# A change to a kernel

A Trainium2 kernel in Tile for eight cores. Each change is traced through the code before it is run; then its result is given, and at the end why.

## The inputs

From the reference program:

~~~python
kernel_name = 'mk_conv_attn_hybrid_d2_conv_nchw128_043e4c'
def setup_float32(seed: int = 0):
    np.random.seed(seed)
    _w = jnp.asarray
    def _rec_inputs():
        import jax
        import jax.numpy as jnp
        _gk = jax.random.key(0)
        x = -0.0005207 + 1.001 * jax.random.normal(jax.random.fold_in(_gk, 1), (4, 128, 64, 64), jnp.float32)
        return x
    x = _rec_inputs()
    def _L0_conv_setup():
        import jax, jax.numpy as jnp
        import numpy as np
        B, C, H, W = (4, 128, 64, 64)
        CQ = C // 2
        key = jax.random.key(0)
        ks = jax.random.split(key, 7)
        std = float(np.sqrt(2.0 / C))
        return {'x': jax.random.normal(ks[0], (B, C, H, W), dtype=jnp.float32), 'Wq': jax.random.normal(ks[1], (CQ, C), dtype=jnp.float32) * std, 'bq': jnp.zeros((CQ,), dtype=jnp.float32), 'Wk': jax.random.normal(ks[2], (CQ, C), dtype=jnp.float32) * std, 'bk': jnp.zeros((CQ,), dtype=jnp.float32), 'Wv': jax.random.normal(ks[3], (C, C), dtype=jnp.float32) * std, 'bv': jnp.zeros((C,), dtype=jnp.float32)}
    _L0_conv_all = _L0_conv_setup()
    _L0_conv_in = {k: v for k, v in _L0_conv_all.items() if k in ('Wq', 'bq', 'Wk', 'bk', 'Wv', 'bv', )}
    del _L0_conv_all
    def _L1_attn_setup():
        import jax, jax.numpy as jnp
        import numpy as np
        B, T, C = (4, 4096, 128)
        key = jax.random.key(0)
        k1, k2, k3, k4 = jax.random.split(key, 4)
        x = jax.random.normal(k1, (B, T, C), dtype=jnp.float32)
        s = 1.0 / np.sqrt(C)
        Wq = jax.random.normal(k2, (C, C), dtype=jnp.float32) * s
        Wk = jax.random.normal(k3, (C, C), dtype=jnp.float32) * s
        Wv = jax.random.normal(k4, (C, C), dtype=jnp.float32) * s
        return {'x': x, 'Wq': Wq, 'Wk': Wk, 'Wv': Wv}
    _L1_attn_all = _L1_attn_setup()
    _L1_attn_in = {k: v for k, v in _L1_attn_all.items() if k in ('Wq', 'Wk', 'Wv', )}
    del _L1_attn_all
    def _L1_ffn_setup():
        import jax, jax.numpy as jnp
        import numpy as np
        BN_EPS = 1e-05
        key = jax.random.key(0)
        k1, k2, k3 = jax.random.split(key, 3)
        B, T, I, H = (64, 2048, 128, 128)
        x = jax.random.normal(k1, (B, T, I), dtype=jnp.float32)
        W = jax.random.normal(k2, (H, I), dtype=jnp.float32) * (1.0 / np.sqrt(I))
        V = jnp.linalg.qr(jax.random.normal(k3, (H, H), dtype=jnp.float32))[0]
        gamma = jnp.ones((H,), dtype=jnp.float32)
        beta = jnp.zeros((H,), dtype=jnp.float32)
        return {'x': x, 'W': W, 'V': V, 'gamma': gamma, 'beta': beta}
    _L1_ffn_all = _L1_ffn_setup()
    _L1_ffn_in = {k: v for k, v in _L1_ffn_all.items() if k in ('W', 'V', 'gamma', 'beta', )}
    del _L1_ffn_all
    return {
        "x": x,
        "L0_conv_Wq": _L0_conv_in["Wq"],
        "L0_conv_bq": _L0_conv_in["bq"],
        "L0_conv_Wk": _L0_conv_in["Wk"],
        "L0_conv_bk": _L0_conv_in["bk"],
        "L0_conv_Wv": _L0_conv_in["Wv"],
        "L0_conv_bv": _L0_conv_in["bv"],
        "L1_attn_Wq": _L1_attn_in["Wq"],
        "L1_attn_Wk": _L1_attn_in["Wk"],
        "L1_attn_Wv": _L1_attn_in["Wv"],
        "L1_ffn_W": _L1_ffn_in["W"],
        "L1_ffn_V": _L1_ffn_in["V"],
        "L1_ffn_gamma": _L1_ffn_in["gamma"],
        "L1_ffn_beta": _L1_ffn_in["beta"],
    }
def setup_inputs():
    return {k: jnp.asarray(v).astype(jnp.bfloat16) for k, v in setup_float32(0).items()}
~~~

## The kernel

This version passes the check below. Parts that the changes do not touch are left out, as marked.

~~~python
from contextlib import ExitStack
import ml_dtypes
import numpy as np
from concourse import bass, mybir
from concourse.libnrt import PhysicalAddress, get_dma_mask_from_physical, logical_to_physical_core_id
BF = mybir.dt.bfloat16
F32 = mybir.dt.float32
ALU = mybir.AluOpType
ACTF = mybir.ActivationFunctionType
AX = mybir.AxisListType
POOL = mybir.EngineType.Pool
GROUPS = [list(range(8))]
NEG = -30000.0
LOK, HIK = 1e-29, 1e30
VBOUND = 1.1
BOUNDC = 32.0
SHIFT = 36.0
CFACT = 1.9
NDVE = 6
PE, ACT, DVE = mybir.EngineType.PE, mybir.EngineType.Activation, mybir.EngineType.DVE
SCALE1 = float(1.0 / np.sqrt(128.0))
def input_shard_spec():
    return {}
def _route(arm, rank):
    logical = arm.logical - arm.logical % 8 + rank
    phys = logical_to_physical_core_id(logical, arm.node_id_4, trn_type="TRN2")
    pa = PhysicalAddress.from_phys(phys)
    return pa, get_dma_mask_from_physical(int(arm) % 128, phys)
def kernel(tc, ins, outs):
    nc = tc.nc
    out = outs[0]
    V, S, T, G = nc.vector, nc.scalar, nc.tensor, nc.gpsimd
# ... lines 33 to 48 left out
    with ExitStack() as es:
        cst = es.enter_context(tc.sbuf_pool(name="cst", bufs=1))
        wk_stack = es.enter_context(ExitStack())
        wk = wk_stack.enter_context(tc.sbuf_pool(name="wk", bufs=4))
        pk_pool = wk_stack.enter_context(tc.sbuf_pool(name="pk", bufs=1))
        ps_stack = es.enter_context(ExitStack())
        psS = ps_stack.enter_context(tc.psum_pool(name="psS", bufs=1))
# ... lines 56 to 58 left out
        def rotate(pool, shape, dt, name, tag, n):
            turn[tag] = turn.get(tag, -1) + 1
            return pool.tile(shape, dt, name=name, tag=f"{tag}{turn[tag] % n}")
        warm = cst.tile([128, 2], F32, name="warm")
        V.memset(warm[:], 0.0)
        S.activation(warm[:, 1:2], warm[:, 0:1], ACTF.Exp)
        xq = [cst.tile([128, 1024], BF, name=f"xq{i}") for i in range(4)]
        xs = [xq[i // 2][:, (i % 2) * 512:(i % 2) * 512 + 512] for i in range(8)]
        xv = ins["x"].rearrange("b c h w -> b c (h w)").rearrange("b c (s q t) -> b c s q t", q=2, t=256)
        for i in range(4):
            eng, par, bat = (nc.sync, par_sp, bat_sp) if i % 2 == 0 else (nc.scalar, par_act, bat_act)
            src = xv[bass.ds(bat, 1), :, 4 * (i % 2):4 * (i % 2) + 4, bass.ds(par if i < 2 else 1 - par, 1), :]
            eng.dma_start(out=xq[i][:].rearrange("c (s t) -> c s t", t=256), in_=src.rearrange("o c s q t -> c (o s q) t"))
        cb = cst.tile([128, 384], BF, name="cb_s")
        cf = cst.tile([128, 260], F32, name="cf_s")
        ca = cst.tile([128, 128], F32, name="ca_s")
        pcs = cst.tile([128, 2], F32, name="pc_s")
        wqk = cst.tile([128, 128], BF, name="wqk")
# ... lines 77 to 86 left out
        for i, n in enumerate(["L0_conv_Wv", "L1_attn_Wq", "L1_attn_Wk", "L1_attn_Wv", "L1_ffn_W", "L1_ffn_V"]):
            wnat[n] = cst.tile([128, 128], BF, name="n_" + n)
        G.dma_start(out=wnat["L0_conv_Wv"][:], in_=ins["L0_conv_Wv"][:, :])
        vecs = cst.tile([128, 4], BF, name="vecs")
# ... lines 91 to 93 left out
        bvrow = cst.tile([1, 128], BF, name="bvrow")
# ... lines 95 to 99 left out
        q0 = [cst.tile([128, 256], BF, name=f"q0_{w}") for w in range(8)]
        ksub = cst.tile([64, 256], BF, name="ksub")
        qsub = cst.tile([64, 128], BF, name="qsub")
        negc = cst.tile([128, 1], F32, name="negc")
        mxb = cst.tile([128, 1], BF, name="mxb")
        k0 = [cst.tile([128, 256], BF, name=f"k0_{i}") for i in range(8)]
        v0 = [cst.tile([128, 4, 132], BF, name=f"v0_{i}") for i in range(8)]
        xT = [cst.tile([128, 4, 128], F32, name=f"xT{w}") for w in range(4)]
        t1 = [cst.tile([128, 4, 128], F32, name=f"t1_{w}") for w in range(4)]
        xl = [[cst.tile([128, 1024], BF, name=f"xl{o}_{w}") for w in range(4)] for o in range(2)]
        vm = [cst.tile([128, 512], BF, name=f"vm{w}") for w in range(4)]
        qp = [cst.tile([128, 512], BF, name=f"qp{w}") for w in range(4)]
        x2 = [cst.tile([128, 2, 264], BF, name=f"x2_{w}") for w in range(4)]
        t2T = [cst.tile([128, 512], F32, name=f"t2T{w}") for w in range(4)]
        tails = cst.tile([128, 64], BF, name="tails")
        rtail = cst.tile([128, 72], BF, name="rtail")
        lsum = cst.tile([128, 33], F32, name="lsum")
        wst = cst.tile([128, 8, 6], F32, name="wst")
        stS = cst.tile([4, 128], F32, name="stS")
        stR = cst.tile([32, 128], F32, name="stR")
        res = [cst.tile([128, 512], BF, name=f"res{w}") for w in range(4)]
        allo = [cst.tile([128, 8, 512], BF, name=f"allo{w}") for w in range(4)]
        mhalf = cst.tile([128, 4], F32, name="mhalf")
        onef = cst.tile([1, 128], F32, name="onef")
        gbb = cst.tile([128, 128], F32, name="gbb")
        vbb = cst.tile([128, 128], F32, name="vbb")
        amat = cst.tile([128, 128], BF, name="amat")
        wv1 = cst.tile([128, 129], BF, name="wv1")
        wfs = cst.tile([128, 128], F32, name="wfs")
        wfT = cst.tile([128, 128], BF, name="wfT")
        vT4 = cst.tile([128, 128], BF, name="vT4")
        vrow = cst.tile([128, 1], F32, name="vrow")
        g5 = cst.tile([128, 2], F32, name="g5")
        st4 = cst.tile([128, 4], F32, name="st4")
        wkT = cst.tile([128, 192], BF, name="wkT")
# ... lines 135 to 144 left out
        def rstd(out_ap, var_ap, n):
            t = wk.tile([128, n], F32, name="vpe", tag=f"vpe{n}")
            tv = t[:].unsqueeze(2) if len(var_ap.shape) == 3 else t[:]
            mh = mhalf[:, 0:n].unsqueeze(2) if len(var_ap.shape) == 3 else mhalf[:, 0:n]
            V.tensor_scalar(tv, var_ap, 1e-5, None, ALU.add)
            G.tensor_tensor(out_ap, tv, mh, ALU.pow)
        def pe_T(src_ap, dt=BF, ident=None, shape=(128, 128)):
            t = rotate(psM, [shape[1], shape[0]], dt, "mT", "m", 2)
            T.transpose(t[:], src_ap, identb if ident is None else ident)
            return t
        head = ExitStack()
        head.enter_context(tc.manual_schedule(engines={PE, ACT, DVE}))
        gst = cst.tile([128, NDVE, 6], F32, name="gst")
        sa = cst.tile([128, 2, 8 - NDVE], F32, name="sa")
        junk = cst.tile([128, 512], BF, name="junk")
        for n, i in enumerate([0, 1, 4, 5, 6, 7]):
            V.bn_stats(gst[:, n, :], xs[i])
        for n, i in enumerate([2, 3]):
            S.activation(junk[:], xs[i], ACTF.Copy, accum_out=sa[:, 0:1, n])
            S.activation(junk[:], xs[i], ACTF.Square, accum_out=sa[:, 1:2, n])
        tq = pe_T(wqk[:])
        wqTf = cst.tile([128, 128], F32, name="wqTf")
        wkTf = cst.tile([128, 64], F32, name="wkTf")
        wvTf = cst.tile([128, 128], F32, name="wvTf")
# ... lines 169 to 172 left out
        def heat(t, n):
            for _ in range(n):
                T.matmul(t, lhsT=identb, rhs=cb[:], start=True, stop=True)
        ht = psO.tile([128, 512], F32, name="heat", tag="O1")
        heat(ht[:, 0:384], 7)
        gmv = cst.tile([128, 4], F32, name="gmv")
# ... lines 179 to 182 left out
        vecf = cst.tile([128, 4], F32, name="vecf")
        G.tensor_copy(vecf[:], vecs[:])
        pg = rotate(psM, [128, 2], F32, "pg", "m", 2)
        T.matmul(pg[:], lhsT=grpd, rhs=gmv[:, 0:2], start=True, stop=True)
        heat(ht[:, 0:384], 7)
        gna = cst.tile([128, 4], F32, name="gna")
        gg = cst.tile([128, 2], F32, name="gg")
# ... lines 190 to 194 left out
        wqT = cst.tile([128, 128], BF, name="wqT")
        wvT = cst.tile([128, 128], BF, name="wvT")
# ... lines 197 to 201 left out
        qb = cst.tile([128, 1], F32, name="qb")
        def q_proj(w, eng=None):
            p = rotate(psM, [128, 256], F32, "pq", "m", 2)
            T.matmul(p[:], lhsT=wqT[:], rhs=xs[w // 2][:, (w % 2) * 256:(w % 2) * 256 + 256], start=True, stop=True)
            if eng is S:
                S.activation(q0[w][:], p[:], ACTF.Identity, bias=qb[:])
            else:
                V.tensor_scalar(q0[w][:], p[:], qb[:], None, ALU.add)
        def k_proj(i, eng=None):
            p = rotate(psM, [128, 256], F32, "pk", "m", 2)
            xi = xs[i].rearrange("c (a r t) -> c a r t", r=2, t=128)
            for r in range(2):
                T.matmul(p[:].rearrange("c (a t) -> c a t", t=128), lhsT=wkT[:, 64 * r:64 * r + 128], rhs=xi[:, :, r, :], start=r == 0, stop=r == 1)
            if eng is S:
                S.copy(k0[i][:], p[:])
            else:
                V.tensor_copy(k0[i][:], p[:])
        def v_proj(i, eng=None):
            p = rotate(psM, [128, 4, 128], F32, "pv", "m", 2)
            for j in range(4):
                T.matmul(p[:, j, :], lhsT=xs[i][:, j * 128:(j + 1) * 128], rhs=wvT[:], start=(j == 0), stop=(j == 3))
            if eng is S:
                S.copy(v0[i][:, :, 0:128], p[:])
            else:
                V.tensor_copy(v0[i][:, :, 0:128], p[:])
        def x_T(w):
            p = rotate(psM, [128, 4, 128], F32, "pxT", "m", 2)
            for j in range(4):
                T.matmul(p[:, j, :], lhsT=xs[w][:, j * 128:(j + 1) * 128], rhs=identb, start=(j == 0), stop=(j == 3))
            V.tensor_tensor(xT[w][:], p[:], vbb[:, None, :].to_broadcast([128, 4, 128]), ALU.add)
        p = rotate(psS, [128, 2, 512], F32, "pks", "S", 2)
        for i in range(8):
            T.matmul(p[:, 0, i * 32:(i + 1) * 32], lhsT=wkT[:, 0:128], rhs=xs[i][:, 0:512:16], start=(i == 0), stop=(i == 7))
        V.tensor_copy(ksub[:], p[0:64, 0, 0:256])
        for i in range(4):
            T.matmul(p[:, 1, i * 32:(i + 1) * 32], lhsT=wqT[:], rhs=xs[i][:, 0:512:16], start=(i == 0), stop=False)
        T.matmul(p[:, 1, 128:129], lhsT=wqTf[:], rhs=gb, start=False, stop=True)
        V.tensor_tensor(qb[:], p[:, 1, 128:129], vecf[:, 0:1], ALU.add)
        V.tensor_scalar(qsub[:], p[0:64, 1, 0:128], qb[0:64, :], None, ALU.add)
        q_proj(0, S)
        k_proj(0, S)
        v_proj(0, S)
        p = psO.tile([128, 512], F32, name="pmx", tag="O0")
        T.matmul(p[:, 0:256], lhsT=qsub[:], rhs=ksub[:], start=True, stop=True)
        V.tensor_reduce(mxb[:], p[:, 0:256], AX.X, ALU.max)
        k_proj(1, S)
        p = psO.tile([128, 512], F32, name="pnc", tag="O1")
        T.matmul(p[:, 0:1], lhsT=ones_b, rhs=mxb[:], start=True, stop=True)
        V.tensor_scalar(negc[:], p[:, 0:1], -CFACT / 128.0, None, ALU.mult)
        v_proj(1)
        k_proj(2)
        v_proj(2)
        k_proj(3)
        head.close()
        def prep_bias():
            G.tensor_scalar(gbb[:], gbb[:], gb, None, ALU.mult)
            bvf = cst.tile([1, 128], F32, name="bvf")
            G.tensor_copy(bvf[:], bvrow[:])
            pvb = rotate(psM, [128, 128], F32, "pvb", "m", 2)
            T.matmul(pvb[:], lhsT=gbb[:], rhs=wvTf[:], start=True, stop=False)
            T.matmul(pvb[:], lhsT=onef[:], rhs=bvf[:], start=False, stop=True)
            V.tensor_copy(vbb[:], pvb[:])
        def prep_attn():
            sh = {}
            for n in ["L1_attn_Wq", "L1_attn_Wk", "L1_attn_Wv"]:
                f = wk.tile([128, 1], F32, name="c0", tag="c0")
                V.tensor_copy(f[:], wnat[n][:, 0:1])
                sh[n] = cst.tile([128, 128], BF, name="sh_" + n)
                V.tensor_scalar(sh[n][:], wnat[n][:], f[:], None, ALU.subtract)
            pA = rotate(psM, [128, 128], F32, "pA", "m", 2)
            T.matmul(pA[:], lhsT=sh["L1_attn_Wq"][:], rhs=sh["L1_attn_Wk"][:], start=True, stop=True)
            V.tensor_scalar(amat[:], pA[:], SCALE1, None, ALU.mult)
            t = pe_T(sh["L1_attn_Wv"][:])
            V.tensor_copy(wv1[:, 0:128], t[:])
        def prep_ffn():
            f = wk.tile([128, 1], F32, name="c0", tag="c0")
            V.tensor_copy(f[:], wnat["L1_ffn_W"][:, 0:1])
            V.tensor_scalar(wfs[:], wnat["L1_ffn_W"][:], f[:], None, ALU.subtract)
            wfb = cst.tile([128, 128], BF, name="wfb")
            V.tensor_copy(wfb[:], wfs[:])
            t = pe_T(wfb[:])
            V.tensor_copy(wfT[:], t[:])
            t = pe_T(wnat["L1_ffn_V"][:])
            V.tensor_scalar(vT4[:], t[:], 0.25, None, ALU.mult)
            vT = cst.tile([128, 128], BF, name="vT")
            V.tensor_copy(vT[:], t[:])
            V.tensor_reduce(vrow[:], wnat["L1_ffn_V"][:], AX.X, ALU.add)
            pG = rotate(psM, [128, 128], F32, "pG", "m", 2)
            T.matmul(pG[:], lhsT=vT[:], rhs=vT[:], start=True, stop=True)
            V.tensor_reduce(lsum[:, 32:33], pG[:], AX.X, ALU.add, apply_absolute_value=True)
            V.tensor_scalar(g5[:, 0:1], vecf[:, 1:2], 0.5, None, ALU.mult)
            V.tensor_scalar(g5[:, 1:2], vecf[:, 2:3], 0.5, None, ALU.mult)
            V.scalar_tensor_tensor(g5[:, 1:2], vrow[:], 0.25, g5[:, 1:2], ALU.mult, ALU.add)
        cc = es.enter_context(tc.collective(
            replica_groups=GROUPS,
            shared_outs=[xl[1][w][:] for w in range(4)] + [rtail[:], stR[:]] + [allo[w][:] for w in range(4)],
            sems=10,
        ))
        sem_x, sem_t, sem_s, sem_o = cc.sems[0:4], cc.sems[4], cc.sems[5], cc.sems[6:10]
        def l0_qk(w, g):
            s = rotate(psS, [128, 2, 512], F32, "S", "S", 2)
            p = rotate(pk_pool, [128, 2, 512], BF, "P", "P", 5)
            m, n = 2, 256
            for a in range(m):
                for r in range(2):
                    kt = 2 * (m * g + a) + r
                    T.matmul(s[:, r, a * n:(a + 1) * n], lhsT=k0[kt // 4][64 * r:64 * r + 64, (kt % 4) // 2 * 128:(kt % 4) // 2 * 128 + 128],
                             rhs=q0[w][64 * r:64 * r + 64, :], start=a == 0, stop=a == m - 1)
            S.activation(p[:, :, 0:m * n], s[:, :, 0:m * n], ACTF.Exp, bias=negc[:])
            return p
        def l0_pv(w, g, p, o):
            m, n = 2, 2
            for a in range(m):
                for r in range(2):
                    kt = 2 * (m * g + a) + r
                    for j in range(n):
                        for h in range(2):
                            T.matmul(o[h][:, j * 129:(j + 1) * 129], lhsT=p[64 * h:64 * h + 64, r, (a * n + j) * 128:(a * n + j + 1) * 128],
                                     rhs=v0[kt // 4][64 * h:64 * h + 64, kt % 4, 0:129], start=(kt == 0 and j == 0), stop=(kt == 31 and j == n - 1))
        def l0_epi_a(lw, o):
            n = 2
            sb = wk.tile([128, 2, 129], F32, name="osb", tag="osb", bufs=2)
            sbf = sb[:].rearrange("c j f -> c (j f)")[:, 0:n * 129]
            with tc.high_priority():
                V.tensor_copy(sbf, o[0][:, 0:n * 129])
                V.tensor_tensor(sbf, sbf, o[1][:, 0:n * 129], ALU.add)
            V.tensor_copy(lsum[:, 2 * lw:2 * lw + n].unsqueeze(2), sb[:, 0:n, 128:129])
            rl = wk.tile([128, 2], F32, name="rl", tag="rl")
            V.reciprocal(rl[:, 0:n], lsum[:, 2 * lw:2 * lw + n])
            mv = wk.tile([128, 2, 2], F32, name="lmv", tag="lmv")
            for j in range(n):
                b = 2 * lw + j
                tt = t1[b // 4][:, b % 4, :]
                V.scalar_tensor_tensor(tt, sb[:, j, 0:128], rl[:, j:j + 1], xT[b // 4][:, b % 4, :], ALU.mult, ALU.add)
                st = wk.tile([128, 6], F32, name="lst", tag="lst")
                V.bn_stats(st[:], tt)
                V.bn_aggr(mv[:, j, :], st[:])
            rs = wk.tile([128, 2], F32, name="lrs", tag="lrs")
            rstd(rs[:, 0:n].unsqueeze(2), mv[:, 0:n, 1:2], n)
            for j in range(n):
                b = 2 * lw + j
                me = xl[0][b // 4]
                V.tensor_scalar(me[:, (b % 4) * 128:(b % 4 + 1) * 128], t1[b // 4][:, b % 4, :], mv[:, j, 0:1], rs[:, j:j + 1], ALU.subtract, ALU.mult)
                G.memset(me[:, (b % 4) * 128:(b % 4) * 128 + 1], 1.0)
        def l0_epi_b(w):
            me = xl[0][w]
            t = rotate(psM, [128, 512], BF, "mT4", "m", 2)
            for j in range(4):
                T.transpose(t[:, j * 128:(j + 1) * 128], me[:, j * 128:(j + 1) * 128], identb)
            V.tensor_copy(me[:, 512:1024], t[:])
            for arm in tc.SwitchCoreId([POOL], n=128):
                pa, mask = _route(arm, arm.logical % 8 ^ 1)
                cc.remote_dma(xl[1][w][:], me[:], remote_sem=sem_x[w], pid=pa.pnc, routing_id=pa.rid, dma_engine_mask=mask)
        def l1_vm(w):
            cc.wait_inc(sem_x[w], 16, acquire=[xl[1][w][:]])
            V.tensor_scalar(vm[w][:], xl[1][w][:, 0:512], pcs[:, 0:1], None, ALU.mult)
        def l1_q(w):
            p = rotate(psM, [128, 512], F32, "pq1", "m", 2)
            T.matmul(p[:], lhsT=amat[:], rhs=xl[0][w][:, 512:1024], start=True, stop=True)
            V.tensor_copy(qp[w][:], p[:])
            sq = wk.tile([128, 512], BF, name="sq", tag="sq")
            V.tensor_tensor(sq[:], qp[w][:], qp[w][:], ALU.mult)
            return sq
        def l1_qb(w, sq):
            p = rotate(psM, [128, 512], F32, "pn", "m", 2)
            T.matmul(p[:], lhsT=ones_b, rhs=sq[:], start=True, stop=True)
            V.tensor_scalar(qp[w][0:1, :], p[0:1, :], -64.0 / BOUNDC, SHIFT - 0.5 * BOUNDC, ALU.mult, ALU.add)
        def l1_units(b):
            u = [[(0, 2 * b, 0, "tri"), (1, 2 * b, 0, "par"), (1, 2 * b + 1, 0, "par"), (0, 2 * b + 1, 128, "tri")]]
            for i in range(b):
                u.append([(0, 2 * i, 0, None), (1, 2 * i, 0, None), (0, 2 * i + 1, 0, None), (1, 2 * i + 1, 0, None)])
            return u
        def l1_qk(b, unit):
            w, c = b // 2, (b % 2) * 256
            s = rotate(psS, [128, 1024], F32, "S1", "S", 2)
            p = rotate(pk_pool, [128, 1536], BF, "P1", "P1", 4)
            for h, (who, kt, c0, mask) in enumerate(unit):
                kx = xl[who][kt // 4][:, 512 + (kt % 4) * 128:512 + (kt % 4 + 1) * 128]
                n = 256 - c0
                T.matmul(s[:, h * 256:h * 256 + n], lhsT=kx, rhs=qp[w][:, c + c0:c + 256], start=h % 2 == 0, stop=h % 2 == 1)
            n = 896 if unit[0][3] else 1024
            S.activation(p[:, 0:n], s[:, 0:n], ACTF.Exp)
            if unit[0][3]:
                d = p[:].rearrange("c (a f) -> c a f", f=768)[:, :, 0:128]
                V.tensor_tensor(d, d, tris[:, None, :].to_broadcast([128, 2, 128]), ALU.mult)
            return p
        def l1_pv(unit, p, u, first, last):
            for h, (who, kt, c0, mask) in enumerate(unit):
                src = vm[kt // 4] if mask == "par" else xl[who][kt // 4]
                vx = src[:, (kt % 4) * 128:(kt % 4 + 1) * 128]
                T.matmul(u[:, c0:256], lhsT=vx, rhs=p[:, h * 256:h * 256 + 256 - c0], start=first and h == 0, stop=last and h == 3)
        def l1_epi_a(b, u):
            w, c = b // 2, 2 * (b % 2)
            us = wk.tile([128, 256], BF, name="us", tag="us")
            V.tensor_copy(us[:], u[:])
            return us
        def l1_epi_b(b, us):
            w, c = b // 2, 2 * (b % 2)
            x2n = wk.tile([128, 2, 128], BF, name="x2n", tag="x2n")
            t2 = wk.tile([128, 2, 128], F32, name="t2", tag="t2")
            t2b = wk.tile([128, 2, 128], BF, name="t2b", tag="t2b")
            rl = wk.tile([128, 2], F32, name="rl", tag="rl")
            mv = wk.tile([128, 2, 2], F32, name="lmv2", tag="lmv2")
            o = rotate(psM, [128, 2, 256], F32, "po1", "m", 2)
            for j in range(2):
                T.matmul(o[:, j, 0:129], lhsT=us[:, j * 128:(j + 1) * 128], rhs=wv1[:], start=j == 0, stop=j == 1)
            ls = lsum[:, 16 + 2 * b:18 + 2 * b]
            V.tensor_copy(ls.unsqueeze(2), o[:, :, 128:129])
            V.reciprocal(rl[:], ls)
            for j in range(2):
                V.scalar_tensor_tensor(t2[:, j, :], o[:, j, 0:128], rl[:, j:j + 1], t1[w][:, c + j, :], ALU.mult, ALU.add)
                st = wk.tile([128, 6], F32, name="lst", tag="lst")
                V.bn_stats(st[:], t2[:, j, :])
                V.bn_aggr(mv[:, j, :], st[:])
            rs = wk.tile([128, 2], F32, name="lrs2", tag="lrs2")
            rstd(rs[:].unsqueeze(2), mv[:, :, 1:2], 2)
            for j in range(2):
                V.tensor_scalar(x2n[:, j, :], t2[:, j, :], mv[:, j, 0:1], rs[:, j:j + 1], ALU.subtract, ALU.mult)
            V.memset(x2n[:, :, 0:1], -1.0)
            G.tensor_copy(t2b[:], t2[:])
            return x2n, t2b
        def l1_epi_c(b, x2n, t2b):
            w, hb = b // 2, b % 2
            t = rotate(psM, [128, 256], BF, "mT2", "m", 2)
            for j in range(2):
                T.transpose(t[:, j * 128:(j + 1) * 128], x2n[:, j, :], identb)
            V.tensor_copy(x2[w][:, hb, 8:264], t[:])
            G.tensor_copy(tails[:, 8 * b:8 * b + 8], x2[w][:, hb, 256:264])
            p = rotate(psM, [128, 256], F32, "pwx", "m", 2)
            T.matmul(p[:], lhsT=wfT[:], rhs=x2[w][:, hb, 8:264], start=True, stop=True)
            V.bn_stats(wst[:, b, :], p[:])
        def l1_epi_d(b, t2b):
            w, hb = b // 2, b % 2
            t = rotate(psM, [128, 256], BF, "mT2", "m", 2)
            for j in range(2):
                T.transpose(t[:, j * 128:(j + 1) * 128], t2b[:, j, :], identb)
            V.tensor_scalar(t2T[w][:, hb * 256:hb * 256 + 256], t[:], 0.5, None, ALU.add)
        prog = [(0, w, g) for w in range(8) for g in range(8)]
        for b in [4, 0, 5, 1, 3, 2, 7, 6]:
            us = l1_units(b)
            prog += [(1, b, (u, i == 0, i == len(us) - 1)) for i, u in enumerate(us)]
        def do_qk(item):
            layer, w, g = item
            return l0_qk(w, g) if layer == 0 else l1_qk(w, g[0])
        later = {}
        def defer(i, fn):
            later.setdefault(i, []).append(fn)
        for i in range(3, 8):
            if i < 7:
                defer(i - 3, lambda i=i: k_proj(i + 1))
            defer(i - 3, lambda i=i: v_proj(i))
        defer(5, prep_bias)
        defer(6, lambda: x_T(0))
        for w in range(1, 4):
            defer(16 * w - 4, lambda w=w: x_T(w))
        defer(3, lambda: q_proj(1))
        for w in range(2, 8):
            defer(8 * w - 6, lambda w=w: q_proj(w))
        defer(11, prep_attn)
        defer(34, prep_ffn)
        for w, at in enumerate([16, 32, 48, 64]):
            defer(at + 4, lambda w=w: l0_epi_b(w))
            box = {}
            defer(at + 6, lambda w=w, box=box: box.update(sq=l1_q(w)))
            defer(at + 8, lambda w=w, box=box: l1_qb(w, box["sq"]))
            defer(at + 12, lambda w=w: l1_vm(w))
        region = es.enter_context(ExitStack())
        acc = None
        nu = 0
        first = es.enter_context(ExitStack())
        first.enter_context(tc.manual_schedule(engines={PE}))
        n = len(prog)
        pend = [do_qk(prog[0]), do_qk(prog[1])]
        for i, item in enumerate(prog):
            layer, w, g = item
            if i + 2 < n:
                pend.append(do_qk(prog[i + 2]))
            p = pend.pop(0)
            if layer == 0:
                last = g == 7
                if g == 0:
                    acc = [psO.tile([128, 512], F32, name=f"O{b}", tag=f"O{b}") for b in range(2)]
                l0_pv(w, g, p, acc)
                if last:
                    l0_epi_a(w, acc)
            else:
                unit, first, last = g
                if first:
                    nu += 1
                    acc = psO.tile([128, 256], F32, name="U", tag=f"O{nu % 2}")
                l1_pv(unit, p, acc, first, last)
                if last:
                    box = {}
                    us = l1_epi_a(w, acc)
                    defer(i + 1, lambda b=w, us=us, box=box: box.update(r=l1_epi_b(b, us)))
                    defer(i + 4, lambda b=w, box=box: l1_epi_c(b, *box["r"]))
                    defer(i + 5 if w != 6 else n + 9, lambda b=w, box=box: l1_epi_d(b, box["r"][1]))
            for fn in later.pop(i, []):
                fn()
            if i == 7:
                first.close()
        tail = es.enter_context(ExitStack())
        tail.enter_context(tc.manual_schedule(engines={PE}))
        hot = rotate(psS, [128, 2, 512], F32, "hot", "S", 2)[:, 0, 0:384]
        for i in sorted(k for k in later if k < n + 9):
            for fn in later.pop(i):
                fn()
            if i == n + 3:
                heat(hot, 3)
        region.close()
        ok = cst.tile([128, 33], F32, name="ok")
        ok2 = cst.tile([128, 33], F32, name="ok2")
        wmv = cst.tile([128, 2], F32, name="wmv")
        V.bn_aggr(wmv[:], wst[:])
        V.tensor_copy(st4[:, 0:1], wmv[:, 0:1])
        V.scalar_tensor_tensor(st4[:, 1:2], wmv[:, 0:1], wmv[:, 0:1], wmv[:, 1:2], ALU.mult, ALU.add)
        V.tensor_scalar(ok[:, 0:32], lsum[:, 0:32], LOK, None, ALU.is_ge)
        V.tensor_scalar(ok2[:, 0:32], lsum[:, 0:32], HIK, None, ALU.is_le)
        V.tensor_tensor(ok[:, 0:32], ok[:, 0:32], ok2[:, 0:32], ALU.mult)
        V.tensor_scalar(ok[:, 32:33], lsum[:, 32:33], VBOUND, None, ALU.is_le)
        V.tensor_reduce(st4[:, 2:3], ok[:], AX.X, ALU.add)
        t = pe_T(st4[:], F32, identf, (128, 4))
        V.tensor_copy(stS[:], t[:])
        inc = cc.remote_dma_broadcast_einops(stR[:], stS[:], remote_sem=sem_s, repeat="R p f -> S (R p) f")
        cc.wait_inc(sem_s, inc, acquire=[stR[:]])
        for arm in tc.SwitchCoreId([POOL], n=128):
            r = arm.logical % 8
            pa, mask = _route(arm, r ^ 1)
            dst, src = (rtail[:, 0:64], tails[:, 0:64]) if r % 2 == 0 else (rtail[:, 8:64], tails[:, 0:56])
            cc.remote_dma(dst, src, remote_sem=sem_t, pid=pa.pnc, routing_id=pa.rid, dma_engine_mask=mask)
        cc.wait_inc(sem_t, 16, acquire=[rtail[:]])
        for fn in later.pop(n + 9):
            fn()
        heat(hot, 4)
        t = rotate(psM, [128, 4], F32, "mst2", "m", 2)
        T.matmul(t[:], lhsT=stR[:], rhs=sels, start=True, stop=True)
        bn = cst.tile([128, 8], F32, name="bn")
        V.tensor_copy(bn[:, 0:4], t[:])
        V.scalar_tensor_tensor(bn[:, 4:5], bn[:, 0:1], bn[:, 0:1], bn[:, 1:2], ALU.mult, ALU.subtract)
        V.tensor_scalar(bn[:, 4:5], bn[:, 4:5], -1.0, 1e-5, ALU.mult, ALU.add)
        G.tensor_tensor(bn[:, 5:6], bn[:, 4:5], mhalf[:, 0:1], ALU.pow)
        V.tensor_tensor(bn[:, 6:7], bn[:, 5:6], g5[:, 0:1], ALU.mult)
        wff = cst.tile([128, 128], BF, name="wff")
        V.tensor_scalar(wff[:, 1:128], wfs[:, 1:128], bn[:, 6:7], None, ALU.mult)
        V.scalar_tensor_tensor(wff[:, 0:1], bn[:, 0:1], bn[:, 6:7], g5[:, 1:2], ALU.mult, ALU.subtract)
        heat(hot, 7)
        t = pe_T(wff[:])
        heat(hot, 2)
        wT2 = cst.tile([128, 128], BF, name="wT2")
        V.tensor_copy(wT2[:], t[:])
        for w in range(4):
            V.tensor_copy(x2[w][:, :, 0:8], rtail[:, 16 * w:16 * w + 16].rearrange("c (s t) -> c s t", s=2))
        lzb = cst.tile([128, 1], BF, name="lzb")
        V.tensor_copy(lzb[:], pcs[:, 1:2])
        cnt_f = cst.tile([128, 1], F32, name="cnt_f")
        V.tensor_scalar(cnt_f[:], bn[:, 2:3], 32.9, None, ALU.is_lt)
        onec = cst.tile([128, 1], F32, name="onec")
        V.memset(onec[:], 1.0)
        t = rotate(psM, [1, 1], F32, "pbad", "m", 2)
        T.matmul(t[:], lhsT=cnt_f[:], rhs=onec[:], start=True, stop=True)
        bad_i = cst.tile([1, 1], mybir.dt.int32, name="bad_i")
        V.tensor_copy(bad_i[:], t[:])
# ... lines 564 to 566 left out
        def gather(w):
            av = allo[w][:].rearrange("c (b q) (s t) -> c b q s t", q=2, t=256)
            for arm in tc.SwitchCoreId([POOL, mybir.EngineType.SP], n=128):
                r = arm.logical % 8
                if r:
                    pa, mask = _route(arm, 0)
                    cc.remote_dma(allo[w][:, r, :], res[w][:], remote_sem=sem_o[w], pid=pa.pnc, routing_id=pa.rid, dma_engine_mask=mask)
                else:
                    cnt = sum(bin(_route_from(arm, i)).count("1") for i in range(1, 8))
                    nc.sync.dma_start(out=ov[:, 0, 2 * w:2 * w + 2, 0, :], in_=res[w][:].rearrange("c (s t) -> c s t", t=256))
# ... lines 577 to 584 left out
        def w_part(w, tau):
            zt = rotate(psZ, [128, 512], F32, f"z{w}", f"z{w}", 2)
            z[w][tau % 2] = zt
            T.matmul(zt[:, 0:128].rearrange("c (s l) -> c s l", s=2), lhsT=wT2[:],
                     rhs=x2[w][:, :, 8 + tau:8 + tau + 253:4], start=True, stop=tau == -8)
            if w == 0 and tau in (-5, -1):
                lane = 1 if tau == -5 else 0
                T.matmul(zt[:, lane:lane + 1], lhsT=ones_b, rhs=lzb[:], start=False, stop=False)
        order = es.enter_context(ExitStack())
        order.enter_context(tc.manual_schedule(engines={PE, ACT}))
        for ws in [(0, 1, 2, 3)]:
            for w in ws:
                w_part(w, -8)
            for tau in range(-8, 4):
                for w in ws:
# ... lines 600 to 602 left out
                    un = wk.tile([128, 128], BF, name="u", tag=f"u{w}")
# ... lines 604 to 617 left out
def _route_from(arm, rank):
    phys = logical_to_physical_core_id(arm.logical - arm.logical % 8 + rank, arm.node_id_4, trn_type="TRN2")
    return get_dma_mask_from_physical(phys, int(arm) % 128)
def _exact(tc, ins, out, wnat, vecf, bvrow, grps, identb, identf, mhalf, bufs):
    nc = tc.nc
    V, S, T, G = nc.vector, nc.scalar, nc.tensor, nc.gpsimd
    X, Q, K, VT = bufs
    iota_d = nc.inline_tensor(np.tile(np.arange(512, dtype=np.float32), (128, 1)), "fb_iota")
    thr_d = nc.inline_tensor((np.arange(128)[:, None] - 512.0 * np.arange(8)[None, :]).astype(np.float32), "fb_thr")
    t1_d = nc.dram_tensor("fb_t1", [128, 4096], F32)
    xh_d = nc.dram_tensor("fb_xh", [128, 4096], BF)
    x2_d = nc.dram_tensor("fb_x2", [128, 4 * 4096], BF)
    t2_d = nc.dram_tensor("fb_t2", [128, 4 * 4096], F32)
    ws_d = nc.dram_tensor("fb_ws", [128, 4 * 48], F32)
    xin = ins["x"].rearrange("b c h w -> b c (h w)")
    with tc.sbuf_pool(name="fbc", bufs=1) as c, tc.sbuf_pool(name="fbw", bufs=1) as w, tc.psum_pool(name="fbp", bufs=1) as pp:
        Ss = c.tile([128, 4096], F32, name="fS")
        P = c.tile([128, 4096], BF, name="fP")
        iota = c.tile([128, 512], F32, name="fiota")
        thr = c.tile([128, 8], F32, name="fthr")
        nc.sync.dma_start(out=iota[:], in_=iota_d[:, :])
        wT = {}
        for i, n in enumerate(["L0_conv_Wq", "L0_conv_Wk", "L0_conv_Wv", "L1_attn_Wq", "L1_attn_Wk", "L1_attn_Wv"]):
            r = 64 if i < 2 else 128
            src = c.tile([r, 128], BF, name=f"fw{i}")
            nc.sync.dma_start(out=src[:], in_=ins[n][:, :])
            p = pp.tile([128, r], BF, name="fpt", tag="t")
            T.transpose(p[:], src[:], identb[0:r, 0:r])
            wT[n] = c.tile([128, r], F32, name=f"fwT{i}")
            V.tensor_copy(wT[n][:], p[:])
        p = pp.tile([128, 128], BF, name="fpt", tag="t")
        T.transpose(p[:], wnat["L1_ffn_W"][:], identb)
        wfF = c.tile([128, 128], BF, name="fwfF")
        V.tensor_copy(wfF[:], p[:])
        bk = c.tile([64, 1], BF, name="fbk")
        nc.sync.dma_start(out=bk[:], in_=ins["L0_conv_bk"][:].rearrange("(p o) -> p o", o=1))
        onef = c.tile([1, 128], F32, name="fone")
        V.memset(onef[:], 1.0)
        bvf = c.tile([1, 128], F32, name="fbv")
        V.tensor_copy(bvf[:], bvrow[:])
        bqk = c.tile([64, 2], F32, name="fbqk")
        V.tensor_copy(bqk[:, 0:1], vecf[0:64, 0:1])
        V.tensor_copy(bqk[:, 1:2], bk[:])
        wb = [c.tile([128, 128], BF, name=f"fwb{i}") for i in range(3)]
        ab = c.tile([128, 2], F32, name="fab")
        bias = c.tile([128, 2], F32, name="fbias")
        vrow = c.tile([128, 128], F32, name="fvrow")
        def rsq(dst, var, eps):
            t = w.tile([128, 1], F32, name="fv", tag="fv")
            V.tensor_scalar(t[:], var, eps, None, ALU.add)
            G.tensor_tensor(dst, t[:], mhalf[:, 0:1], ALU.pow)
        def project(n, r, dst, i, b):
            p = pp.tile([128, 512], F32, name="fpp", tag="p", bufs=2)
            T.matmul(p[0:r, :], lhsT=wb[i][:, 0:r], rhs=X[:, n * 512:(n + 1) * 512], start=True, stop=True)
            V.tensor_scalar(dst[0:r, n * 512:(n + 1) * 512], p[0:r, :], b, None, ALU.add)
        def values(j):
            p = pp.tile([128, 512], F32, name="fpp", tag="p", bufs=2)
            T.matmul(p[:, 0:128], lhsT=X[:, j * 128:(j + 1) * 128], rhs=wb[2][:], start=True, stop=True)
            V.tensor_tensor(VT[:, j * 128:(j + 1) * 128], p[:, 0:128], vrow[:], ALU.add)
        def attend(iq, r, scale, causal):
            qt = w.tile([128, 128], BF, name="fq", tag="fq")
            V.tensor_copy(qt[0:r, :], Q[0:r, bass.ds(iq, 128)])
            for n in range(8):
                p = pp.tile([128, 512], F32, name="fpp", tag="p", bufs=2)
                T.matmul(p[:], lhsT=qt[0:r, :], rhs=K[0:r, n * 512:(n + 1) * 512], start=True, stop=True)
                if causal:
                    pen = w.tile([128, 512], F32, name="fpen", tag="fpen")
                    V.tensor_scalar(pen[:], iota[:], thr[:, n:n + 1], -1e30, ALU.is_gt, ALU.mult)
                    V.tensor_tensor(Ss[:, n * 512:(n + 1) * 512], p[:], pen[:], ALU.add)
                else:
                    V.tensor_copy(Ss[:, n * 512:(n + 1) * 512], p[:])
            if causal:
                V.tensor_scalar(thr[:], thr[:], 128.0, None, ALU.add)
            m = w.tile([128, 2], F32, name="fm", tag="fm")
# ... lines 692 to 694 left out
            l = w.tile([128, 1], F32, name="fl", tag="fl")
            V.tensor_reduce(l[:], P[:], AX.X, ALU.add)
            V.reciprocal(l[:], l[:])
            o = pp.tile([128, 128], F32, name="fo", tag="o")
            for j in range(32):
                p = pp.tile([128, 128], BF, name="fpt", tag="t")
                T.transpose(p[:], P[:, j * 128:(j + 1) * 128], identb)
                pt = w.tile([128, 128], BF, name="fPT", tag="fPT", bufs=2)
# ... lines 703 to 705 left out
        def norm(t, dst):
            st = w.tile([128, 6], F32, name="fst", tag="fst")
            mv = w.tile([128, 3], F32, name="fmv", tag="fmv")
            V.bn_stats(st[:], t)
            V.bn_aggr(mv[:, 0:2], st[:])
            rsq(mv[:, 2:3], mv[:, 1:2], 1e-5)
            V.tensor_scalar(dst, t, mv[:, 0:1], mv[:, 2:3], ALU.subtract, ALU.mult)
        def turn(src, dt, ident):
            p = pp.tile([128, 128], dt, name="ftu", tag="u")
            T.transpose(p[:], src, ident)
            d = w.tile([128, 128], dt, name="ftd", tag="ftd" + str(dt))
            V.tensor_copy(d[:], p[:])
            return d
        with tc.For_i(0, 4, 1) as ib:
            nc.sync.dma_start(out=X[:].rearrange("c (o t) -> c o t", o=1), in_=xin[bass.ds(ib, 1), :, :].rearrange("o c t -> c o t"))
            st = w.tile([128, 8, 6], F32, name="fgst", tag="fgst")
            for n in range(8):
                V.bn_stats(st[:, n, :], X[:, n * 512:(n + 1) * 512])
            mv = w.tile([128, 4], F32, name="fgmv", tag="fgmv")
            V.bn_aggr(mv[:, 0:2], st[:])
            V.scalar_tensor_tensor(mv[:, 1:2], mv[:, 0:1], mv[:, 0:1], mv[:, 1:2], ALU.mult, ALU.add)
            p = pp.tile([128, 512], F32, name="fpp", tag="p", bufs=2)
# ... lines 728 to 733 left out
            for i, n in enumerate(["L0_conv_Wq", "L0_conv_Wk", "L0_conv_Wv"]):
                r = 64 if i < 2 else 128
                V.tensor_scalar(wb[i][:, 0:r], wT[n][:], ab[:, 0:1], None, ALU.mult)
                if i < 2:
                    p = pp.tile([128, 512], F32, name="fpp", tag="p", bufs=2)
                    T.matmul(p[0:64, 0:1], lhsT=wT[n][:], rhs=ab[:, 1:2], start=True, stop=True)
                    V.tensor_tensor(bias[0:64, i:i + 1], p[0:64, 0:1], bqk[:, i:i + 1], ALU.add)
            gbb = w.tile([128, 128], F32, name="fgbb", tag="fgbb")
            V.memset(gbb[:], 1.0)
            V.tensor_scalar(gbb[:], gbb[:], ab[:, 1:2], None, ALU.mult)
            p = pp.tile([128, 512], F32, name="fpp", tag="p", bufs=2)
# ... lines 745 to 752 left out
            with tc.For_i(0, 4096, 128) as iq:
                o, l = attend(iq, 64, 1.0, False)
                xc = w.tile([128, 128], BF, name="fxc", tag="fxc")
                V.tensor_copy(xc[:], X[:, bass.ds(iq, 128)])
                xt = turn(xc[:], BF, identb)
                t1 = w.tile([128, 128], F32, name="ft1", tag="ft1")
                V.scalar_tensor_tensor(t1[:], o[:], l[:], xt[:], ALU.mult, ALU.add)
                nc.sync.dma_start(out=t1_d[:, bass.ds(iq, 128)], in_=t1[:])
                xn = w.tile([128, 128], BF, name="fxn", tag="fxn")
# ... lines 762 to 767 left out
            V.memset(bias[:], 0.0)
            for i, n in enumerate(["L1_attn_Wq", "L1_attn_Wk", "L1_attn_Wv"]):
                V.tensor_copy(wb[i][:], wT[n][:])
            for n in range(8):
# ... lines 772 to 775 left out
            with tc.For_i(0, 4096, 128) as iq:
                o, l = attend(iq, 128, SCALE1, True)
                t1 = w.tile([128, 128], F32, name="ft1", tag="ft1")
                nc.sync.dma_start(out=t1[:], in_=t1_d[:, bass.ds(iq, 128)])
                t2 = w.tile([128, 128], F32, name="ft2", tag="ft2")
                V.scalar_tensor_tensor(t2[:], o[:], l[:], t1[:], ALU.mult, ALU.add)
                xn = w.tile([128, 128], BF, name="fxn", tag="fxn")
# ... lines 783 to 789 left out
            st = w.tile([128, 8, 6], F32, name="fgst", tag="fgst")
            for n in range(8):
                p = pp.tile([128, 512], F32, name="fpp", tag="p", bufs=2)
# ... lines 793 to 795 left out
        sta = w.tile([128, 32, 6], F32, name="fsta", tag="fsta")
        nc.sync.dma_start(out=sta[:].rearrange("c n s -> c (n s)"), in_=ws_d[:, :])
        mv = w.tile([128, 4], F32, name="fbmv", tag="fbmv")
# ... lines 799 to 802 left out
        vF = c.tile([128, 128], F32, name="fvF")
        vT = c.tile([128, 128], F32, name="fvT")
        V.tensor_copy(vF[:], wnat["L1_ffn_V"][:])
        p = pp.tile([128, 128], F32, name="ftu", tag="u")
        T.transpose(p[:], vF[:], identf)
        V.tensor_copy(vT[:], p[:])
        y = c.tile([128, 4], F32, name="fy")
# ... lines 810 to 813 left out
        with tc.For_i(0, 4096, 64) as it:
            xc = w.tile([128, 4, 64], BF, name="fsx", tag="fsx")
            tt = w.tile([128, 4, 64], F32, name="fs2", tag="fs2")
            nc.sync.dma_start(out=xc[:], in_=x2v[:, :, bass.ds(it, 64)])
            nc.sync.dma_start(out=tt[:], in_=t2v[:, :, bass.ds(it, 64)])
            p = pp.tile([128, 512], F32, name="fpp", tag="p", bufs=2)
            T.matmul(p[:, 0:256], lhsT=wfF[:], rhs=xc[:].rearrange("c b t -> c (b t)"), start=True, stop=True)
            z = w.tile([128, 4, 64], F32, name="fz", tag="fz")
            V.tensor_scalar(z[:].rearrange("c b t -> c (b t)"), p[:, 0:256], mv[:, 2:3], mv[:, 3:4], ALU.mult, ALU.subtract)
            r = w.tile([128, 4, 64], BF, name="fr", tag="fr")
            for k in range(64):
                ps = pp.tile([128, 4], F32, name="fps", tag="s")
                T.matmul(ps[:], lhsT=vT[:], rhs=y[:], start=True, stop=True)
                a = w.tile([128, 4], F32, name="fa", tag="fa", bufs=2)
# ... lines 828 to 833 left out
~~~

## The check

Each version is built for the chip and then run in the instruction-level simulator with its race detector on. The run must end, and the outputs must be finite and agree with the reference within bounds. A version can fail by a data race, a semaphore race, a deadlock, NaN or inf, wrong values, a read of memory that it has not written, or a refusal by the build. The simulator fills memory that was never written with NaN and refuses most reads of bytes that still belong to an earlier tile. Tile gives a tile its slot at its first write; tiles of one tag take their slots in the order in which the code first writes them, while other ready work may be reordered; a deadlock over slots is found when the kernel is built.

## Change 1, to the kernel above

~~~diff
--- before.py
+++ after.py
@@ -300,7 +300,7 @@
         sem_x, sem_t, sem_s, sem_o = cc.sems[0:4], cc.sems[4], cc.sems[5], cc.sems[6:10]
         def l0_qk(w, g):
             s = rotate(psS, [128, 2, 512], F32, "S", "S", 2)
-            p = rotate(pk_pool, [128, 2, 512], BF, "P", "P", 5)
+            p = rotate(pk_pool, [128, 2, 512], BF, "P", "P", 7)
             m, n = 2, 256
             for a in range(m):
                 for r in range(2):
@@ -374,7 +374,7 @@
         def l1_qk(b, unit):
             w, c = b // 2, (b % 2) * 256
             s = rotate(psS, [128, 1024], F32, "S1", "S", 2)
-            p = rotate(pk_pool, [128, 1536], BF, "P1", "P1", 4)
+            p = rotate(pk_pool, [128, 1536], BF, "P1", "P1", 6)
             for h, (who, kt, c0, mask) in enumerate(unit):
                 kx = xl[who][kt // 4][:, 512 + (kt % 4) * 128:512 + (kt % 4 + 1) * 128]
                 n = 256 - c0
@@ -436,10 +436,12 @@
             for j in range(2):
                 T.transpose(t[:, j * 128:(j + 1) * 128], t2b[:, j, :], identb)
             V.tensor_scalar(t2T[w][:, hb * 256:hb * 256 + 256], t[:], 0.5, None, ALU.add)
-        prog = [(0, w, g) for w in range(8) for g in range(8)]
-        for b in [4, 0, 5, 1, 3, 2, 7, 6]:
-            us = l1_units(b)
-            prog += [(1, b, (u, i == 0, i == len(us) - 1)) for i, u in enumerate(us)]
+        prog, begin, end = [], {}, {}
+        for layer, b in [(0, 0), (0, 1), (0, 2), (0, 3), (1, 0), (0, 4), (1, 1), (0, 5), (1, 2), (0, 6), (1, 3), (0, 7), (1, 4), (1, 5), (1, 7), (1, 6)]:
+            us = l1_units(b) if layer else range(8)
+            begin[layer, b] = len(prog)
+            prog += [(1, b, (u, i == 0, i == len(us) - 1)) if layer else (0, b, u) for i, u in enumerate(us)]
+            end[layer, b] = len(prog)
         def do_qk(item):
             layer, w, g = item
             return l0_qk(w, g) if layer == 0 else l1_qk(w, g[0])
@@ -453,13 +455,13 @@
         defer(5, prep_bias)
         defer(6, lambda: x_T(0))
         for w in range(1, 4):
-            defer(16 * w - 4, lambda w=w: x_T(w))
+            defer(begin[0, 2 * w] - 4, lambda w=w: x_T(w))
         defer(3, lambda: q_proj(1))
         for w in range(2, 8):
-            defer(8 * w - 6, lambda w=w: q_proj(w))
+            defer(begin[0, w] - 6, lambda w=w: q_proj(w))
         defer(11, prep_attn)
         defer(34, prep_ffn)
-        for w, at in enumerate([16, 32, 48, 64]):
+        for w, at in enumerate([end[0, 2 * w + 1] for w in range(4)]):
             defer(at + 4, lambda w=w: l0_epi_b(w))
             box = {}
             defer(at + 6, lambda w=w, box=box: box.update(sq=l1_q(w)))
@@ -474,8 +476,9 @@
         pend = [do_qk(prog[0]), do_qk(prog[1])]
         for i, item in enumerate(prog):
             layer, w, g = item
-            if i + 2 < n:
-                pend.append(do_qk(prog[i + 2]))
+            ahead = 2 if i < 8 else 4
+            while len(pend) <= ahead and i + len(pend) < n:
+                pend.append(do_qk(prog[i + len(pend)]))
             p = pend.pop(0)
             if layer == 0:
                 last = g == 7
~~~

### Trace

**1. The diff, hunk by hunk.**
- `l0_qk`: tags `P0`..`P6` replace `P0`..`P4` in `pk_pool`, 2048 bytes each per partition.
- `l1_qk`: six `P1` tags replace four, 3072 bytes each.
- `prog`: layer 1 blocks are interleaved with layer 0 blocks; `begin` and `end` record item indices.
- Deferrals: `x_T`, `q_proj` and the `l0_epi_b` / `l1_q` / `l1_qb` / `l1_vm` chain take indices from `begin` and `end`.
- Main loop: score lookahead is 2 up to item 7, then 4.

**2. Space.** Growth is 2 x 2048 + 2 x 3072 = 10240 bytes per partition. The printed `cst` tiles come to roughly 129 KB (`allo` 32768, `xl` 16384), `wk` to about 21 KB, and `pk` now to 32768 bytes. That is about 182 KB against the roughly 208 KiB usable that the Trainium skill's SBUF page gives. Some lines are left out, but no shortage shows.

**3. Does the deeper lookahead exhaust the probability tiles?** From item 8 `pend` reaches five entries before its pop. At most five P or P1 tiles are live, against seven and six tags. The two `S` tags recycle after each `Exp`, which needs no later PV. For `O0` and `O1`, accumulators are first written in `l1_pv` / `l0_pv` in program order, each after the previous block's evacuation was emitted. No slot cycle follows from these tags.

**4. Item indices.** `l1_units(b)` has b + 1 units.
- (0,0)..(0,3): 0 to 31. (1,0): 32. (0,4): 33-40. (1,1): 41-42.
- (0,5): 43-50. (1,2): 51-53. (0,6): 54-61. (1,3): 62-65. (0,7): 66-73.
- (1,4): 74-78. (1,5): 79-84. (1,7): 85-92. (1,6): 93-99. So n = 100.

The chain's `at` is 16, 32, 51, 74:

| w | epi_b | l1_q | l1_qb | l1_vm |
|---|---|---|---|---|
| 0 | 20 | 22 | 24 | 28 |
| 1 | 36 | 38 | 40 | 44 |
| 2 | 55 | 57 | 59 | 63 |
| 3 | 78 | 80 | 82 | 86 |

**5. Layer 0 producers.** `q_proj(w)` runs at `begin - 6` while the first score block is emitted at `begin - 4`. For w=2 that is 10 against 12; for w=7 it is 60 against 62. `q_proj(1)` at 3 precedes item 8's scores at iteration 6. `x_T` runs at 12, 29 and 50, before the epilogues at 23, 40 and 61. At i = 8 the while loop appends 10, 11 and 12, all block (0,1). These close.

**6. Layer 1 scores, first trip: is `xl[1][0]` acquired before it is read?** At i = 28 `pend` holds 28..31, so `pend.append(do_qk(prog[i + len(pend)]))` emits item 32, which is (1,0). Its unit contains `(1, 2 * b, 0, "par")`, hence `kx = xl[1][0][:, 512:640]` is a matmul operand. The wait, `cc.wait_inc(sem_x[w], 16, acquire=[xl[1][w][:]])`, is in `l1_vm(0)`. That is popped by `for fn in later.pop(i, [])` of iteration 28, at the bottom of the body, after the score emission. The read therefore precedes the acquire in program order. Nothing orders it after the peer's remote DMA; it may see unwritten bytes or race with the landing write. With lookahead 2 it would have been emitted at 30, after the wait. This is a fault.

**7. Middle trips.** (1,1) is emitted from 37, after 28. (1,2) is emitted from 47, after the wait at 44. (1,4) is emitted from 70, after 63. These hold.

**8. Last group, w = 3.** Item 85 is (1,7) unit 0, emitted at 81; item 86 at 82, before that iteration's deferred calls. `l1_qb(3)`, which writes `qp[w][0:1, :]`, runs only at the end of 82. Items 85 and 86 therefore use query row 0 without the shift, while item 87 uses it: mixed shifts inside one softmax. Item 85 also reads `xl[1][3]` five iterations ahead of the wait at 86. Items 86 to 90 are also emitted before that wait, but their units `i = 1..6` use keys up to kt = 11, so only item 85 needs the window 3 remote tile.

**9. Correction to step 8.** Unit index k of b = 7 uses i = k - 1, so items 86 to 90 cover i = 0..4, kt up to 9. The conclusion is unchanged.

**10. Is `vm[3]` written before its PV read?** At i = 85 `l1_pv` takes unit 0, where `(1, 14, 0, "par")` gives `src = vm[kt // 4]` = `vm[3]`. Its only printed writer is `V.tensor_scalar(vm[w][:], xl[1][w][:, 0:512], ...)` in `l1_vm(3)`, called at iteration 86. So the matmul reading `vm[3]` is traced one whole iteration before the tile's first write. No dependency can make it wait for a later write; the later write is instead ordered after this read. The tile is a one-buffer `cst` tile with no earlier content. Every schedule that respects program-order dependencies reads bytes nobody has written. For w = 0, `l1_pv` at 32 follows the write at 28, and w = 1 and 2 are written at 44 and 63, before 51 and 74, so only window 3 fails this way.

**11. Tail.** Block (1,6) ends at 99, so its deferred calls fall at 100, 103 and 109. `heat(hot, 3)` at n + 3 = 103 still has a key, and `later.pop(n + 9)` finds 109. The closing `first.close()` at i = 7 runs before the name `first` is rebound at item 32. These close.

**12. Weighing.** Two read-before-write faults and one stale-row fault stand. The `vm[3]` read is certain on every schedule: the memory has no writer before it. The `xl[1][0]` and `xl[1][3]` reads precede their acquires; depending on the peer's arrival they appear as an unwritten read or as an unordered access, so a data race is the nearest alternative. If tracing or slot assignment meets the `vm[3]` read, a refusal or a cycle between the read and its later write is also conceivable. The mixed shift would show only as wrong values afterwards. The forecast is failure by a read of memory that was never written.

Verdict before the run: it reads memory that it has not written, or goes out of bounds (chance of passing: 3 in 100).

### Result

The version read memory that it had not written, or went out of bounds.

~~~text
concourse.bass_interp.WorkerFailure: Worker process crashed during simulation: 1 (exit code 1), 2 (exit code 1), 3 (exit code 1), 4 (exit code 1), 5 (exit code 1), 6 (exit code 1), 7 (exit code 1), 8 (exit code 1)
Worker 1 raised RuntimeError: Attempt to read data for sbuf tensor xl1_0_198 (id: 64) accessed memory that's uninitialized
(The other workers' errors are in this exception's `raised`, and on stderr.)
~~~

## Trying a fix

Step 6 found it: `xl1_0_198` is `xl[1][0]`, read by item 32's scores at 28 before `l1_vm(0)` declares its wait. Steps 8 and 10 name the same slip for window 3. The chain must finish by 27 and 80; shortening its offsets keeps interleaving and lookahead.

~~~diff
--- before.py
+++ after.py
@@ -465,7 +465,7 @@
             defer(at + 4, lambda w=w: l0_epi_b(w))
             box = {}
-            defer(at + 6, lambda w=w, box=box: box.update(sq=l1_q(w)))
-            defer(at + 8, lambda w=w, box=box: l1_qb(w, box["sq"]))
-            defer(at + 12, lambda w=w: l1_vm(w))
+            defer(at + 5, lambda w=w, box=box: box.update(sq=l1_q(w)))
+            defer(at + 6, lambda w=w, box=box: l1_qb(w, box["sq"]))
+            defer(at + 6, lambda w=w: l1_vm(w))
         region = es.enter_context(ExitStack())
         acc = None
~~~

The last two calls now fall at 22, 38, 57 and 80, before the first dependent scores at 28, 47, 70 and 81. Thus the wait, row 0 of `qp` and `vm` precede all their readers in program order. No tile or byte is added. The margin for window 3 is one iteration. Vector may meet the peer's wait sooner, but the send precedes it by two iterations; a hidden ordering fault in the new interleaving remains the main risk. Chance of passing: 85 in 100.

The patched version passed the check.

The run confirms that with the earlier calls the check finds no unwritten read, race or deadlock; the version was not run on a chip. The patch cures the fault and keeps the interleaving and the lookahead of four. It shortens distances in the program: send to wait shrinks from eight iterations to two, `l1_q` to `l1_qb` from two to one. Only the `xl[1][0]` read was seen failing; the window 3 part is not proven separately.

## Why change 1 failed

The rule, settled from the tools: `wait_inc` by default holds no engine, and this core's later accesses of the acquired buffer wait for the count. A score read traced earlier does not wait for it.

The original kernel was protected by distance: layer 1 began at item 64, first emitted at 62, after `l1_vm(2)` at 60. A chip could read stale bytes: the Trainium skill's DMA page makes the full completion count the proof that data landed.

The trace in hindsight. The forecast was right, and step 6 holds the reported cause. Step 12 rested the verdict on "the `vm[3]` read", which the run did not report. Step 12 also counts "Two read-before-write faults" where steps 6, 8 and 10 name three such reads: `xl[1][0]`, `xl[1][3]` and `vm[3]`. Step 8 is false in "`i = 1..6` use keys up to kt = 11": items 86 to 90 have i = 0..4 and kt up to 9, as step 9 says. No run reported the `vm[3]` read or the row 0 shift; the patched version has neither, since `l1_qb(3)` and `l1_vm(3)` both fall at 80, before item 85 is emitted at 81. Step 2's space sum covers only the printed tiles, as the step says.

To carry over. When a change reorders work items or deepens the lookahead around a declared remote wait, compare for each block the iteration that emits its first read with the one that traces the wait, and recount the last window as well as the first.
